# A change to a kernel

A Trainium2 kernel in Tile for eight cores. Each change is traced through the code before it is run; then its result is given, and at the end why.

## The inputs

From the reference program:

~~~python
kernel_name = 'mk_prb_d1_jaxref_r8_ab6775'
_drawn_inputs = setup_float32
def setup_float32(seed: int=0):
    np.random.seed(seed)
    _w = jnp.asarray
    def _L0_attn_setup():
        import jax, jax.numpy as jnp
        import numpy as np
        NUM_HEADS = 16
        PAD_ID = 0.0
        key = jax.random.key(0)
        ks = jax.random.split(key, 9)
        B, T, C = (2, 256, 128)
        x = jax.random.normal(ks[0], (B, T, C), dtype=jnp.float32)
        lim = (6.0 / (C + C)) ** 0.5
        def w(k):
            return jax.random.uniform(k, (C, C), dtype=jnp.float32, minval=-lim, maxval=lim)
        def b(k):
            return jax.random.uniform(k, (C,), dtype=jnp.float32)
        return {'x': x, 'wq_w': w(ks[1]), 'wq_b': b(ks[2]), 'wk_w': w(ks[3]), 'wk_b': b(ks[4]), 'wv_w': w(ks[5]), 'wv_b': b(ks[6]), 'wo_w': w(ks[7]), 'wo_b': b(ks[8])}
    _L0_attn_in = _L0_attn_setup()
    def _L0_ffn_setup():
        import jax, jax.numpy as jnp
        import numpy as np
        N_EXP = 8
        TOP_K = 2
        CAPACITY_FACTOR = 1.25
        key = jax.random.key(0)
        ks = jax.random.split(key, 5)
        B, T, D = (4, 128, 128)
        H = 4 * D
        E = N_EXP
        x = jax.random.normal(ks[0], (B, T, D), jnp.float32)
        gate_w = jax.random.normal(ks[1], (D, E), jnp.float32) * 0.02
        c_fc = jax.random.normal(ks[2], (E, D, H), jnp.float32) * 0.02
        fc_bias = jnp.zeros((E, 1, H), jnp.float32)
        c_proj = jax.random.normal(ks[3], (E, H, D), jnp.float32) * 0.02
        proj_bias = jnp.zeros((E, 1, D), jnp.float32)
        return dict(x=x, gate_w=gate_w, c_fc=c_fc, fc_bias=fc_bias, c_proj=c_proj, proj_bias=proj_bias)
    _L0_ffn_in = _L0_ffn_setup()
    _d = {'L0_attn_x': _L0_attn_in['x'], 'L0_attn_wq_w': _L0_attn_in['wq_w'], 'L0_attn_wq_b': _L0_attn_in['wq_b'], 'L0_attn_wk_w': _L0_attn_in['wk_w'], 'L0_attn_wk_b': _L0_attn_in['wk_b'], 'L0_attn_wv_w': _L0_attn_in['wv_w'], 'L0_attn_wv_b': _L0_attn_in['wv_b'], 'L0_attn_wo_w': _L0_attn_in['wo_w'], 'L0_attn_wo_b': _L0_attn_in['wo_b'], 'L0_ffn_gate_w': _L0_ffn_in['gate_w'], 'L0_ffn_c_fc': _L0_ffn_in['c_fc'], 'L0_ffn_fc_bias': _L0_ffn_in['fc_bias'], 'L0_ffn_c_proj': _L0_ffn_in['c_proj'], 'L0_ffn_proj_bias': _L0_ffn_in['proj_bias']}
    _x0 = _d['L0_attn_x']
    _d['L0_attn_x'] = jax.random.normal(jax.random.fold_in(jax.random.key(0), 1), (8, 512, 128), dtype=_x0.dtype)
    del _x0
    return _d
def setup_float32(seed=0):
    import zlib
    import numpy as np
    out = dict(_drawn_inputs(seed))
    spreads = {'L0_ffn_fc_bias': (0.0, 0.625), 'L0_ffn_proj_bias': (0.0, 0.1)}
    factors = {'L0_attn_wk_b': 8.0}
    for name, (base, spread) in spreads.items():
        noise = np.random.default_rng([zlib.crc32(name.encode()), seed]).standard_normal(out[name].shape)
        drawn = base * np.exp(spread * noise) if base else spread * noise
        out[name] = jnp.asarray(drawn.astype(out[name].dtype))
    for name, factor in factors.items():
        out[name] = (out[name] * factor).astype(out[name].dtype)
    return out
def setup_inputs():
    return {k: jnp.asarray(v).astype(jnp.bfloat16) for k, v in setup_float32(0).items()}
~~~

## The kernel

This version passes the check below.

~~~python
from contextlib import ExitStack
import numpy as np
import concourse.bass as bass
import concourse.tile as tile
from concourse import mybir
from concourse.libnrt import (
    PhysicalAddress,
    get_dma_mask_from_physical,
    logical_to_physical_core_id,
)
F32 = mybir.dt.float32
BF = mybir.dt.bfloat16
U32 = mybir.dt.uint32
F16 = mybir.dt.float16
ALU = mybir.AluOpType
ACTF = mybir.ActivationFunctionType
AX = mybir.AxisListType
ET = mybir.EngineType
GROUPS = [list(range(8))]
ALL = ("core_a", "core_b", "hbm")
C0 = 192
HC = C0 // 2
NS = 8 * C0
def input_shard_spec():
    return {"L0_attn_x": (ALL, None, None)}
def b3(ap, shape, pat, **kw):
    return ap.rearrange(pat, **kw).to_broadcast(shape)
def kernel(tc, ins, outs):
    nc = tc.nc
    x = ins["L0_attn_x"]
    out = outs[0]
    CAP = 1280.0
    SCALE = 8 ** -0.5
    LIM = (80.0 / SCALE) ** 2 / 128
    V_ = nc.vector
    G_ = nc.gpsimd
    A_ = nc.scalar
    T_ = nc.tensor
    lt = np.zeros((8, 8), np.float32)
    for p in range(8):
        lt[p, :p] = 1.0
    lt_dram = nc.inline_tensor(lt, name="lt_tab")
    yd = nc.dram_tensor("yd", [NS, 128], BF)
    with (
        tc.sbuf_pool(name="const", bufs=1) as cp,
        tc.sbuf_pool(name="work", bufs=1) as wp,
        tc.sbuf_pool(name="pp", bufs=5) as pp,
        tc.sbuf_pool(name="hp", bufs=8) as hp,
        tc.psum_pool(name="psS", bufs=2) as psS,
        tc.psum_pool(name="psV", bufs=1) as psV,
        tc.psum_pool(name="psM", bufs=1) as psM,
        tc.psum_pool(name="psG", bufs=2) as psG,
        tc.manual_schedule(),
        ExitStack() as stack,
    ):
        Y = wp.tile([HC, 16, 128], BF, name="Y")
        Yg = wp.tile([128, 2, 4, 128], BF, name="Yg")
        xgT = wp.tile([128, NS], BF, name="xgT")
        fin = [wp.tile([128, 256], BF, name=f"fin{h}") for h in range(2)]
        acc = wp.tile([128, 4, 128], F32, name="acc")
        NG = 12
        units = [("x", n) for n in range(NG)] + [("g", e) for e in range(8)] + [("x", n) for n in range(NG, 32)]
        live = {}
        hs = {}
        pvs = {}
        pvb = {}
        full = set(range(4, 10)) | set(range(17, 32))
        busy = (0, 1)
        def pre_unit(u):
            if u >= len(units):
                return
            kind, n = units[u]
            S = psS.tile([128, 4, 256], F32, name="S", tag="S")
            live[u] = [S, None]
            if kind == "x":
                j, g, kt = n // 8, n % 8 // 4, n % 4
                for i in range(2):
                    if j < 2:
                        q_ = QM[:, :, 128 * j:128 * (j + 1)]
                    else:
                        q_ = QM[:, :, 256:512].rearrange("c i (b p) -> c i b p", p=128)[:, :, :, 64 * (j - 2):64 * (j - 1)]
                    r = slice(32 * (2 * g + i), 32 * (2 * g + i) + 32)
                    So = S[:, 2 * i:2 * i + 2, :].rearrange("p a b -> p (a b)")
                    if n in full:
                        T_.matmul(So, lhsT=KM[2 * g + i][:, 128 * kt:128 * (kt + 1)], rhs=q_, start=True, stop=True)
                    else:
                        T_.matmul(So, lhsT=kb[r, 128 * kt:128 * (kt + 1)], rhs=q_[r], start=True, stop=True)
            else:
                for t in range(4):
                    T_.matmul(S[:, t, 0:C0], lhsT=W1[:, n, t:512:4], rhs=xgT[:, C0 * n:C0 * (n + 1)],
                              start=True, stop=True)
        def act_unit(u):
            kind, n = units[u]
            S = live[u][0]
            if kind == "x":
                P = pp.tile([128, 8, 128], BF, name="P", tag="P")
                A_.activation(P[:].rearrange("p h q -> p (h q)"), S[:].rearrange("p a b -> p (a b)"), ACTF.Exp,
                              scale=SCALE if n else sc0[:])
            else:
                P = hp.tile([128, 4, C0], BF, name="H", tag="H")
                A_.activation(P[:], S[:, :, 0:C0], ACTF.Gelu)
            live[u][1] = P
        def post_unit(u):
            kind, n = units[u]
            P = live.pop(u)[1]
            if kind == "x":
                j, g, kt = n // 8, n % 8 // 4, n % 4
                if n % 8 == 0:
                    pvb[j] = psV.tile([128, 512], F32, name="pv", tag="pv")
                    pvs[j] = pvb[j][:, 0:144].rearrange("p (h d) -> p h d", d=9)
                for i in range(8):
                    h = 8 * g + i
                    T_.matmul(pvs[j][:, h, :], lhsT=P[:, i, :], rhs=V[:, kt, h, :],
                              start=(n % 8 == 0 and i == 0), stop=(kt == 3), skip_group_check=True)
                if u in busy:
                    for i in range(2):
                        T_.matmul(pvb[j][:, 256:496], lhsT=ones[:], rhs=xnT[:, 0:240], start=False, stop=True,
                                  skip_group_check=True)
            else:
                hs[n] = P
        def y_half(q):
            n, hf = q // 2, q % 2
            if not hf:
                pvs["y"] = psG.tile([HC, 2, 128], F32, name="y", tag="g")
            y = pvs["y"]
            for t in range(4):
                T_.matmul(y[:, hf, :], lhsT=hs[n][:, t, HC * hf:HC * (hf + 1)], rhs=W2[:, n, t, :],
                          start=(t == 0), stop=(t == 3))
            if hf:
                V_.tensor_tensor(Y[:, 2 * n:2 * n + 2, :], y[:],
                                 b3(pb[0:HC, n, :], [HC, 2, 128], "p (o d) -> p o d", o=1), op=ALU.add)
            if q % 4 == 3:
                e2 = n // 2
                nc.sync.dma_start(out=yd[4 * HC * e2:4 * HC * (e2 + 1), :].rearrange("(c p) d -> p c d", p=HC),
                                  in_=Y[:, 4 * e2:4 * e2 + 4, :])
        ot = {}
        def fin1(j, half=2):
            pv = pvs[j]
            if half != 1:
                ot[j] = wp.tile([128, 16, 8], BF, name=f"o{j}")
            sl = [slice(0, 8), slice(8, 16), slice(0, 16)][half]
            n = sl.stop - sl.start
            rec = wp.tile([128, 16], F32, name=f"rec{j}{half}")
            V_.reciprocal(rec[:, sl], pv[:, sl, 8])
            V_.tensor_tensor(ot[j][:, sl, :], pv[:, sl, 0:8], b3(rec[:, sl], [128, n, 8], "p (h o) -> p h o", o=1), op=ALU.mult)
        def fin2(j):
            pso = psM.tile([128, 128], BF, name="pso", tag="m")
            T_.transpose(pso[:], ot[j][:].rearrange("p h d -> p (h d)"), ident[:])
            oT = wp.tile([128, 128], BF, name=f"oT{j}")
            V_.tensor_scalar(oT[:], pso[:], colsT[:, 1:2], None, op0=ALU.add)
            ot[j] = oT
        def fin3(j):
            psa = psM.tile([128, 256], F32, name="psa", tag="m")
            if j < 2:
                T_.matmul(psa[:, 0:128], lhsT=ot[j][:], rhs=WT[:, 3, :], start=True, stop=True)
                V_.scalar_tensor_tensor(acc[:, j, :], psa[:, 0:128], good[:], acc[:, j, :], op0=ALU.mult, op1=ALU.add)
            else:
                sl = slice(64 * (j - 2), 64 * (j - 1))
                for b in range(2):
                    T_.matmul(psa[sl, 128 * b:128 * (b + 1)], lhsT=ot[j][:, 64 * b:64 * (b + 1)], rhs=WT[:, 3, :],
                              start=True, stop=True)
                V_.scalar_tensor_tensor(fin[1][sl, :], psa[sl, :], good[sl, :], acc[sl, 2:4, :].rearrange("p j d -> p (j d)"),
                                        op0=ALU.mult, op1=ALU.add)
        eps = cp.tile([128, 1], F32, name="eps")
        V_.memset(eps[:], 1e-5)
        ones = cp.tile([128, 128], BF, name="ones")
        V_.memset(ones[:], 1.0)
        eps4 = cp.tile([128, 4], F32, name="eps4")
        V_.memset(eps4[:], 1e-5)
        mhalf = cp.tile([128, 4], F32, name="mhalf")
        V_.memset(mhalf[:], -0.5)
        scr = cp.tile([128, 1], F32, name="scr")
        A_.activation(scr[:], eps[:], ACTF.Exp)
        def azero(o):
            A_.activation(o, ones[:, 0:1].to_broadcast([128, o.shape[1]]), ACTF.Copy, scale=0.0)
        kb = wp.tile([128, 512], BF, name="kb")
        KM = [wp.tile([128, 512], BF, name=f"KM{r}") for r in range(4)]
        QM = wp.tile([128, 4, 512], BF, name="QM")
        V_.memset(KM[2][:], 0.0)
        V_.memset(KM[3][:], 0.0)
        azero(KM[0][:])
        azero(KM[1][:])
        outbuf = [cp.tile([128, 8, 256], BF, name=f"outbuf{h}") for h in range(2)]
        V_.memset(outbuf[0][:], 0.0)
        azero(outbuf[1][:, 4:8, :].rearrange("p r c -> p (r c)"))
        onesf = cp.tile([128, 128], F32, name="onesf")
        V_.memset(onesf[:], 1.0)
        good = cp.tile([128, 1], F32, name="good")
        V_.memset(good[:], 1.0)
        ident = cp.tile([128, 128], BF, name="ident")
        G_.memset(ident[:], 0.0)
        G_.affine_select(out=ident[:], in_=ident[:], compare_op=ALU.not_equal, fill=1.0, base=0,
                         pattern=[[-1, 128]], channel_multiplier=1)
        hm = cp.tile([128, 16], F32, name="hm")
        G_.memset(hm[:], 1.0)
        G_.affine_select(out=hm[:], in_=hm[:], compare_op=ALU.is_ge, fill=0.0, base=0,
                         pattern=[[-8, 16]], channel_multiplier=1)
        G_.affine_select(out=hm[:], in_=hm[:], compare_op=ALU.is_ge, fill=0.0, base=7,
                         pattern=[[8, 16]], channel_multiplier=-1)
        G_.memset(outbuf[1][:, 0:4, :], 0.0)
        hm4 = cp.tile([128, 4], F32, name="hm4")
        V_.tensor_reduce(hm4[:], hm[:].rearrange("p (r i) -> p i r", i=4), axis=AX.X, op=ALU.add)
        hx = cp.tile([128, 4, 128], BF, name="hx")
        G_.tensor_copy(hx[:], b3(hm4[:], [128, 4, 128], "p (h o) -> p h o", o=1))
        X = cp.tile([128, 4, 128], BF, name="X")
        nc.sync.dma_start(out=X[:], in_=x[:, :, :].rearrange("a (p j) c -> p (a j) c", j=4))
        W4 = [cp.tile([128, 128], BF, name=f"W4{i}") for i in range(4)]
        colb = cp.tile([128, 2], BF, name="colb")
        gw = cp.tile([128, 8], BF, name="gw")
        nc.sync.dma_start(out=W4[0][:], in_=ins["L0_attn_wq_w"][:, :])
        nc.sync.dma_start(out=W4[1][:], in_=ins["L0_attn_wk_w"][:, :])
        nc.sync.dma_start(out=colb[:, 0:1], in_=ins["L0_attn_wq_b"][:].rearrange("(c o) -> c o", o=1))
        nc.sync.dma_start(out=W4[2][:], in_=ins["L0_attn_wv_w"][:, :])
        nc.sync.dma_start(out=gw[:], in_=ins["L0_ffn_gate_w"][:, :])
        nc.sync.dma_start(out=W4[3][:], in_=ins["L0_attn_wo_w"][:, :])
        nc.sync.dma_start(out=colb[:, 1:2], in_=ins["L0_attn_wv_b"][:].rearrange("(c o) -> c o", o=1))
        W1 = cp.tile([128, 8, 512], BF, name="W1")
        W1b = cp.tile([128, 8, 512], BF, name="W1b")
        nc.sync.dma_start(out=W1[127:128, :, :], in_=ins["L0_ffn_fc_bias"][:, :, :].rearrange("e o h -> o e h"))
        for h in range(2):
            sl = slice(4 * h, 4 * h + 4)
            nc.sync.dma_start(out=W1[0:127, sl, :], in_=ins["L0_ffn_c_fc"][sl, 0:127, :].rearrange("e d h -> d e h"))
            nc.sync.dma_start(out=W1b[0:127, sl, :],
                              in_=ins["L0_ffn_c_fc"][sl, 127:128, :].rearrange("e o h -> o e h").broadcast_to([127, 4, 512]))
        px = psS.tile([128, 2, 512], F32, name="px", tag="S")
        pst = psV.tile([128, 4, 128], BF, name="pst", tag="pv")
        pK = psG.tile([128, 512], F32, name="pK", tag="g")
        psw = psG.tile([128, 4, 128], BF, name="psw", tag="g")
        pA = psM.tile([128, 128], F32, name="pA", tag="m")
        st = wp.tile([128, 4, 6], F32, name="st")
        mv = wp.tile([128, 4, 2], F32, name="mv")
        rstd = wp.tile([128, 4], F32, name="rstd")
        ve = wp.tile([128, 4], F32, name="ve")
        xn = wp.tile([128, 4, 128], BF, name="xn")
        xT = wp.tile([128, 512], BF, name="xT")
        xnT = wp.tile([128, 512], BF, name="xnT")
        qT = wp.tile([128, 512], BF, name="qT")
        colsT = cp.tile([128, 2], F32, name="colsT")
        WT = cp.tile([128, 4, 128], BF, name="WT")
        S48 = [128, 4, 8]
        S248 = [128, 2, 4, 8]
        pre = wp.tile(S248, F32, name="pre")
        rsum = wp.tile([128, 16], F32, name="rsum")
        hmR = wp.tile([128, 16], BF, name="hmR")
        sq = wp.tile([128, 512], BF, name="sq")
        junk = wp.tile([128, 64], F32, name="junk")
        viol = wp.tile([128, 2], F32, name="viol")
        sc0 = wp.tile([128, 1], F32, name="sc0")
        ok0 = wp.tile([128, 1], F32, name="ok0")
        hm4s = wp.tile([128, 4], F32, name="hm4s")
        psg = px[:, 1, 0:40].rearrange("p (j e) -> p j e", e=8)
        def rpow(a, b):
            G_.tensor_tensor(ve[:, a:b], mv[:, a:b, 1], eps4[:, a:b], op=ALU.add)
            G_.tensor_tensor(rstd[:, a:b], ve[:, a:b], mhalf[:, a:b], op=ALU.pow)
        def warmup(n, o=pK):
            for _ in range(n):
                T_.matmul(o[:, 0:128], lhsT=ones[:], rhs=ones[:], start=True, stop=True)
        def qmask(i, a, b):
            V_.tensor_scalar(QM[:, i, a:b], qT[:, a:b], hm4s[:, i:i + 1], None, op0=ALU.mult)
        def norm(j, eng=V_):
            eng.tensor_scalar(xn[:, j, :], X[:, j, :], mv[:, j, 0:1], rstd[:, j:j + 1],
                              op0=ALU.subtract, op1=ALU.mult)
            if j < 3:
                T_.transpose(pst[:, j, :], xn[:, j, :], ident[:])
        warmup(17)
        for j in range(4):
            T_.matmul(px[:, 0, 128 * j:128 * (j + 1)], lhsT=X[:, j, :], rhs=ident[:], start=True, stop=True)
        for i in range(2):
            T_.transpose(psw[:, i, :], W4[i][:], ident[:])
        warmup(8)
        V_.bn_stats(st[:, 0, :], X[:, 0, :])
        V_.bn_aggr(mv[:, 0, :], st[:, 0, :])
        rpow(0, 1)
        A_.copy(WT[:, 0:2, :], psw[:, 0:2, :])
        for j in range(1, 4):
            V_.bn_stats(st[:, j, :], X[:, j, :])
        for j in range(1, 4):
            V_.bn_aggr(mv[:, j, :], st[:, j, :])
        rpow(1, 4)
        T_.matmul(px[:, 1, 128:256], lhsT=WT[:, 1, :], rhs=WT[:, 1, :], start=True, stop=True)
        norm(0)
        T_.transpose(psw[:, 2, :], W4[2][:], ident[:])
        warmup(2)
        V_.tensor_copy(colsT[:, 0:1], colb[:, 0:1])
        V_.tensor_reduce(rsum[:], px[:, 1, 128:256].rearrange("p (h d) -> p h d", d=8), axis=AX.X, op=ALU.add,
                         apply_absolute_value=True)
        V_.tensor_copy(xnT[:, 0:128], pst[:, 0, :])
        T_.matmul(pK[:, 0:128], lhsT=WT[:, 1, :], rhs=xnT[:, 0:128], start=True, stop=True)
        T_.matmul(pA[:], lhsT=WT[:, 0, :], rhs=xnT[:, 0:128], start=True, stop=True)
        A_.copy(xT[:], px[:, 0, :])
        for j in range(4):
            T_.matmul(psg[:, j, :], lhsT=xT[:, 128 * j:128 * (j + 1)], rhs=gw[:], start=True, stop=True)
        T_.matmul(psg[:, 4, :], lhsT=ones[:], rhs=gw[:], start=True, stop=True)
        A_.copy(kb[:, 0:128], pK[:, 0:128])
        V_.memset(pre[:, :, 0, :], 0.0)
        V_.tensor_tensor(hmR[:], rsum[:], hm[:], op=ALU.mult)
        norm(1)
        V_.tensor_scalar(qT[:, 0:128], pA[:], colsT[:, 0:1], None, op0=ALU.add)
        lgs = wp.tile([128, 5, 8], F32, name="lgs")
        A_.copy(lgs[:], psg[:])
        A_.activation(sq[:, 0:128], qT[:, 0:128], ACTF.Square)
        T_.transpose(psw[:, 3, :], W4[3][:], ident[:])
        A_.copy(WT[:, 2:4, :], psw[:, 2:4, :])
        norm(2)
        norm(3, G_)
        T_.transpose(pst[:, 3, :], xn[:, 3, :], ident[:])
        lg = wp.tile(S48, F32, name="lg")
        G_.tensor_tensor(lg[:], lgs[:, 4:5, :].to_broadcast(S48), mv[:, :, 0:1].to_broadcast(S48), op=ALU.mult)
        G_.tensor_tensor(lg[:], lgs[:, 0:4, :], lg[:], op=ALU.subtract)
        V_.tensor_tensor(QM[:, :, 0:128], b3(qT[:, 0:128], [128, 4, 128], "p (o q) -> p o q", o=1), hx[:], op=ALU.mult)
        T_.matmul(px[:, 1, 64:80], lhsT=sq[:, 0:128], rhs=hmR[:], start=True, stop=True)
        V_.tensor_scalar(junk[:, 0:16], px[:, 1, 64:80], LIM, 0.0, op0=ALU.is_gt, op1=ALU.add, accum_out=viol[:, 0:1])
        pre_unit(0)
        T_.matmul(px[:, 1, 80:81], lhsT=onesf[:], rhs=viol[:, 0:1], start=True, stop=True)
        km = wp.tile([128, 4], F32, name="km")
        V = wp.tile([128, 4, 16, 9], BF, name="V")
        V_.tensor_copy(xnT[:, 128:512], pst[:, 1:4, :].rearrange("p a b -> p (a b)"))
        T_.matmul(pK[:, 128:512], lhsT=WT[:, 1, :], rhs=xnT[:, 128:512], start=True, stop=True)
        V_.tensor_tensor(km[:], X[:, :, 0], mv[:, :, 0], op=ALU.not_equal)
        V_.tensor_scalar(sc0[:], px[:, 1, 80:81], 0.5, SCALE, op0=ALU.is_lt, op1=ALU.mult)
        V_.tensor_scalar(ok0[:], px[:, 1, 80:81], 0.5, None, op0=ALU.is_lt)
        psq = psG.tile([128, 384], F32, name="psq", tag="g")
        T_.matmul(psq[:], lhsT=WT[:, 0, :], rhs=xnT[:, 128:512], start=True, stop=True)
        def kearly(a, b):
            V_.tensor_scalar(kb[:, a:b], pK[:, a:b], ok0[:], None, op0=ALU.mult)
        kearly(128, 256)
        warmup(5, pA)
        pre_unit(1)
        kearly(256, 512)
        psv = psM.tile([128, 4, 128], F32, name="psv", tag="m")
        for j in range(4):
            T_.matmul(psv[:, j, :], lhsT=xnT[:, 128 * j:128 * (j + 1)], rhs=WT[:, 2, :], start=True, stop=True)
        V_.tensor_scalar(V[:, 0, :, 0:8], psv[:, 0, :].rearrange("p (h d) -> p h d", d=8),
                             km[:, 0:1], None, op0=ALU.mult)
        V_.tensor_copy(V[:, :, :, 8], b3(km[:], [128, 4, 16], "p (j o) -> p j o", o=1))
        def vcols():
            V_.tensor_tensor(V[:, 1:4, :, 0:8], psv[:, 1:4, :].rearrange("p j (h d) -> p j h d", d=8),
                             b3(km[:, 1:4], [128, 3, 16, 8], "p (j h d) -> p j h d", h=1, d=1), op=ALU.mult)
        def route_q():
            V_.tensor_scalar(qT[:, 128:512], psq[:], colsT[:, 0:1], None, op0=ALU.add)
        upper = cp.tile([128, 128], BF, name="upper")
        G_.affine_select(out=upper[:], in_=ones[:], compare_op=ALU.is_gt, fill=0.0, base=0,
                         pattern=[[1, 128]], channel_multiplier=-1)
        iota8 = cp.tile([128, 8], F32, name="iota8")
        G_.iota(iota8[:], pattern=[[1, 8]], base=0, channel_multiplier=0, allow_small_or_imprecise_dtypes=True)
        rowno = cp.tile([128, C0], F16, name="rowno")
        G_.iota(rowno[:], pattern=[[1, C0]], base=1, channel_multiplier=0, allow_small_or_imprecise_dtypes=True)
        bo = cp.tile([128, 128], BF, name="bo")
        nc.sync.dma_start(out=bo[:], in_=ins["L0_attn_wo_b"][:].rearrange("(o c) -> o c", o=1).broadcast_to([128, 128]))
        W2 = cp.tile([128, 8, 4, 128], BF, name="W2")
        nc.sync.dma_start(out=W2[:], in_=ins["L0_ffn_c_proj"][:, :, :].rearrange("e (p t) d -> p e t d", t=4))
        pb = cp.tile([128, 8, 128], BF, name="pb")
        nc.sync.dma_start(out=pb[:], in_=ins["L0_ffn_proj_bias"][:, :, :].rearrange("e o d -> o e d").broadcast_to([128, 8, 128]))
        pid = nc.sync.partition_id()
        ltm = cp.tile([128, 8], F32, name="ltm")
        nc.sync.dma_start(out=ltm[:], in_=lt_dram[bass.ds(pid, 1), :].broadcast_to([128, 8]))
        m8 = wp.tile([128, 4, 8], F32, name="m8")
        i8 = wp.tile([128, 4, 8], U32, name="i8")
        i8f = wp.tile([128, 2, 4], F32, name="i8f")
        oh = wp.tile(S248, F32, name="oh")
        tot = wp.tile([128, 2, 8], BF, name="tot")
        lower = wp.tile([128, 2, 8], F32, name="lower")
        mine = wp.tile([1, 18], F32, name="mine")
        V_.memset(mine[:, 17:18], 0.0)
        slot = wp.tile([128, 2, 4], F32, name="slot")
        vk = wp.tile([128, 2, 4], F32, name="vk")
        gidx = wp.tile([128, 2, 4], U32, name="gidx")
        xs = wp.tile([128, 4, 128], BF, name="xs")
        G = wp.tile([128, 4, NS], BF, name="G")
        ohs = wp.tile(S48, F32, name="ohs")
        rsel = wp.tile(S48, F32, name="rsel")
        keep = wp.tile(S248, F32, name="keep")
        over = wp.tile([1, 8, 9], F32, name="over")
        nbad = wp.tile([1, 1], F32, name="nbad")
        bad = wp.tile([1, 1], U32, name="bad")
        every = wp.tile([1, 8, 18], F32, name="every")
        every16 = wp.tile([1, 8, 18], F16, name="every16")
        onesh = cp.tile([1, 128], F16, name="onesh")
        V_.memset(onesh[:], 1.0)
        dl = wp.tile([128, 4], F32, name="dl")
        ed = wp.tile([128, 4], F32, name="ed")
        wk = wp.tile([128, 2, 4], F32, name="wk")
        wf = wp.tile([128, 2, 4], F32, name="wf")
        def w1_bias(t):
            sl = slice(2 * t, 2 * t + 2)
            G_.tensor_tensor(W1[0:127, sl, :], W1[0:127, sl, :], W1b[0:127, sl, :], op=ALU.subtract)
        for r in (2, 3):
            G_.tensor_copy(KM[r][32 * r:32 * r + 32, :], kb[32 * r:32 * r + 32, :])
        for r in (0, 1):
            G_.tensor_copy(KM[r][32 * r:32 * r + 32, :], kb[32 * r:32 * r + 32, :])
        G_.tensor_copy(xs[:], xn[:])
        G_.memset(xs[:, :, 127:128], 1.0)
        w1_bias(0)
        w1_bias(1)
        def bound_a():
            V_.tensor_tensor(sq[:, 128:320], qT[:, 128:320], qT[:, 128:320], op=ALU.mult)
            V_.tensor_tensor(sq[:, 320:512], qT[:, 320:512], qT[:, 320:512], op=ALU.mult)
        def bound_b():
            pz = psG.tile([128, 64], F32, name="pz", tag="g")
            pvs["pz"] = pz
            for j in range(3):
                T_.matmul(pz[:, 16 * j:16 * (j + 1)], lhsT=sq[:, 128 * (j + 1):128 * (j + 2)], rhs=hmR[:], start=True, stop=True)
            V_.tensor_scalar(junk[:, 16:64], pz[:, 0:48], LIM, viol[:, 0:1], op0=ALU.is_gt, op1=ALU.add, accum_out=viol[:, 1:2])
        def bound_c():
            pz = pvs["pz"]
            T_.matmul(pz[:, 48:49], lhsT=onesf[:], rhs=viol[:, 1:2], start=True, stop=True)
        def bound_d():
            pz = pvs["pz"]
            V_.scalar_tensor_tensor(hm4s[:], pz[:, 48:49].to_broadcast([128, 4]), 0.5, hm4[:], op0=ALU.is_lt, op1=ALU.mult)
            V_.tensor_scalar(mine[:, 8:9], pz[0:1, 48:49], 1000.0, None, op0=ALU.mult)
        def route_m():
            for j in range(4):
                V_.max(m8[:, j, :], lg[:, j, :])
        def route_a():
            V_.tensor_tensor(dl[:], m8[:, :, 1], m8[:, :, 0], op=ALU.subtract)
            for j in range(4):
                V_.max_index(i8[:, j, :], m8[:, j, :], lg[:, j, :])
            V_.tensor_tensor(dl[:], dl[:], rstd[:], op=ALU.mult)
            V_.tensor_copy(i8f[:].rearrange("p k j -> p j k"), i8[:, :, 0:2])
        def route_a2():
            V_.tensor_tensor(oh[:], b3(iota8[:], S248, "p (a b e) -> p a b e", a=1, b=1),
                             b3(i8f[:], S248, "p k (j o) -> p k j o", o=1), op=ALU.is_equal)
            V_.tensor_copy(pre[:, :, 1, :], oh[:, :, 0, :])
            V_.tensor_tensor(pre[:, :, 2, :], oh[:, :, 0, :], oh[:, :, 1, :], op=ALU.add)
            V_.tensor_tensor(ohs[:], oh[:, 0], oh[:, 1], op=ALU.add)
            V_.tensor_tensor(pre[:, :, 3, :], pre[:, :, 2, :], oh[:, :, 2, :], op=ALU.add)
            V_.tensor_tensor(tot[:], pre[:, :, 3, :], oh[:, :, 3, :], op=ALU.add)
        def route_b():
            psc = psM.tile([128, 2, 16], F32, name="psc", tag="m")
            T_.matmul(psc[:, 0, :], lhsT=upper[:], rhs=tot[:].rearrange("p k e -> p (k e)"), start=True, stop=True)
            T_.matmul(psc[:, 1, :], lhsT=ones[:], rhs=tot[:].rearrange("p k e -> p (k e)"), start=True, stop=True)
            bound_d()
            qmask(0, 128, 256)
            V_.tensor_copy(lower[:], psc[:, 0, :].rearrange("p (k e) -> p k e", k=2))
            V_.tensor_copy(mine[:].rearrange("p (k e) -> p k e", k=2)[:, :, 0:8], psc[0:1, 1, :].rearrange("p (k e) -> p k e", k=2))
            V_.tensor_tensor(pre[:], pre[:], b3(lower[:], S248, "p k (o e) -> p k o e", o=1), op=ALU.add)
            qmask(1, 128, 256)
            a48 = wp.tile(S48, F32, name="a48")
            V_.tensor_tensor(a48[:], pre[:, 0], pre[:, 1], op=ALU.add)
            qmask(2, 128, 256)
            qmask(3, 128, 256)
            V_.scalar_tensor_tensor(rsel[:], a48[:], 1.0, ohs[:], op0=ALU.add, op1=ALU.mult)
        def route_c():
            tmp2 = wp.tile(S248, F32, name="tmp2")
            V_.tensor_tensor(tmp2[:], oh[:], b3(rsel[:], S248, "p (o j) e -> p o j e", o=1), op=ALU.mult)
            V_.tensor_reduce(vk[:], tmp2[:], axis=AX.X, op=ALU.add)
            V_.scalar_tensor_tensor(slot[:], i8f[:], float(C0), vk[:], op0=ALU.mult, op1=ALU.add)
            V_.tensor_scalar(vk[:], vk[:], float(C0), None, op0=ALU.is_le)
            V_.scalar_tensor_tensor(gidx[:], slot[:], 1.0, vk[:], op0=ALU.subtract, op1=ALU.mult)
        def hot(t, js=range(4), eng=V_):
            for j in js:
                for e in (2 * t, 2 * t + 1):
                    eng.tensor_scalar(G[:, j, C0 * e:C0 * (e + 1)], rowno[:], rsel[:, j, e:e + 1], None, op0=ALU.is_equal)
        def moe_in(t, js):
            n = 2 * C0
            for j in js:
                if j == 0:
                    pvs["xg"] = psG.tile([128, n], F32, name=f"psxg{t}", tag="g")
                T_.matmul(pvs["xg"][:], lhsT=xs[:, j, :], rhs=G[:, j, n * t:n * (t + 1)], start=(j == 0), stop=(j == 3))
                if j == 3:
                    V_.tensor_copy(xgT[:, n * t:n * (t + 1)], pvs["xg"][:])
        def exchange(cc):
            inc = cc.remote_dma_broadcast_einops(every[:], mine[:], remote_sem=cc.sems[3], repeat="R p f -> S p R f")
            hot(3, (2, 3), eng=G_)
            w1_bias(2)
            w1_bias(3)
            cc.wait_inc(cc.sems[3], inc, acquire=[every[:]])
            G_.tensor_tensor(acc[:], X[:], b3(bo[:], [128, 4, 128], "p (o c) -> p o c", o=1), op=ALU.add)
        def weights_a():
            A_.activation(ed[:], dl[:], ACTF.Exp)
        def weights_b():
            V_.tensor_scalar(wk[:, 1, :], ed[:], 1.0, None, op0=ALU.add)
            V_.reciprocal(wk[:, 0, :], wk[:, 1, :])
            V_.tensor_tensor(wk[:, 1, :], wk[:, 0, :], ed[:], op=ALU.mult)
            pse = psM.tile([128, 8, 18], F32, name="pse", tag="m")
            T_.matmul(pse[:].rearrange("p r e -> p (r e)"), lhsT=onesh[:], rhs=every16[:].rearrange("p r e -> p (r e)"),
                      start=True, stop=True)
            cnt = wp.tile([128, 8, 18], F32, name="cnt")
            V_.tensor_tensor(cnt[:], pse[:], b3(ltm[:], [128, 8, 18], "p (r o) -> p r o", o=1), op=ALU.mult)
            base9 = wp.tile([128, 2, 9], F32, name="base")
            base = base9[:, :, 0:8]
            V_.tensor_reduce(base9[:].rearrange("p k e -> p (k e)"), cnt[:].rearrange("p r e -> p e r"), axis=AX.X, op=ALU.add)
            tot1 = wp.tile([128, 8], F32, name="tot1")
            V_.tensor_reduce(tot1[:], pse[:, :, 0:8].rearrange("p r e -> p e r"), axis=AX.X, op=ALU.add)
            V_.tensor_tensor(base9[:, 1, 0:8], base9[:, 1, 0:8], tot1[:], op=ALU.add)
            V_.tensor_tensor(keep[:], pre[:], b3(base, S248, "p k (o e) -> p k o e", o=1), op=ALU.add)
            V_.tensor_scalar(keep[:], keep[:], CAP, None, op0=ALU.is_lt)
            V_.tensor_tensor(keep[:], keep[:], oh[:], op=ALU.mult)
            V_.tensor_reduce(wf[:], keep[:], axis=AX.X, op=ALU.add)
            V_.tensor_tensor(wf[:], wf[:], wk[:], op=ALU.mult)
            V_.scalar_tensor_tensor(wf[:], wf[:], good[:], vk[:], op0=ALU.mult, op1=ALU.mult)
        def check():
            V_.tensor_copy(colsT[:, 1:2], colb[:, 1:2])
            V_.tensor_tensor(over[:], every[:, :, 0:9], every[:, :, 9:18], op=ALU.add)
            V_.tensor_scalar(over[:], over[:], C0 + 0.5, 0.0, op0=ALU.is_gt, op1=ALU.add, accum_out=nbad[:])
            V_.tensor_copy(every16[:], every[:])
            V_.tensor_scalar(bad[:], nbad[:], 0.5, None, op0=ALU.is_gt)
        def fallback():
            flag = nc.values_load(bad[0:1, 0:1], min_val=0, max_val=1)
            with tc.If(flag == 1, preferred_fallthrough_block=False):
                weights_b()
                wt = wp.tile(S48, F32, name="wt")
                for k in range(2):
                    V_.tensor_tensor(keep[:, k], keep[:, k], b3(wk[:, k, :], S48, "p (j o) -> p j o", o=1), op=ALU.mult)
                V_.tensor_tensor(wt[:], keep[:, 0], keep[:, 1], op=ALU.add)
                V_.memset(good[:], 0.0)
                V_.tensor_tensor(acc[:], X[:], b3(bo[:], [128, 4, 128], "p (o c) -> p o c", o=1), op=ALU.add)
                pen = wp.tile([128, 4], F32, name="pen")
                V_.tensor_scalar(pen[:], km[:], 1.0, 1e30, op0=ALU.subtract, op1=ALU.mult)
                D = wp.tile([128, 4, 128], BF, name="D")
                for j in range(4):
                    V_.tensor_scalar(D[:, j, :], ident[:], pen[:, j:j + 1], None, op0=ALU.mult)
                pT = psG.tile([128, 4, 128], BF, name="pT", tag="g")
                for j in range(4):
                    T_.transpose(pT[:, j, :], xs[:, j, :], ident[:])
                xsT = wp.tile([128, 512], BF, name="xsT")
                V_.tensor_copy(xsT[:], pT[:].rearrange("p j t -> p (j t)"))
                KS = wp.tile([128, 4, 512], BF, name="KS")
                QS = wp.tile([128, 4, 512], BF, name="QS")
                O = wp.tile([128, 4, 4, 4, 8], BF, name="OS")
                V5 = V[:].rearrange("p t (r i) d -> p t r i d", i=4)
                pk = psG.tile([128, 512], F32, name="pk", tag="g")
                T_.matmul(pk[:], lhsT=WT[:, 1, :], rhs=xnT[:], start=True, stop=True)
                pq = psG.tile([128, 512], F32, name="pq", tag="g")
                T_.matmul(pq[:], lhsT=WT[:, 0, :], rhs=xnT[:], start=True, stop=True)
                qb = wp.tile([128, 512], BF, name="qb")
                V_.tensor_scalar(qb[:], pq[:], colsT[:, 0:1], None, op0=ALU.add)
                V_.memset(KS[:], 0.0)
                for r in range(4):
                    V_.tensor_copy(KS[32 * r:32 * r + 32, r, :], pk[32 * r:32 * r + 32, :])
                    V_.tensor_scalar(QS[:, r, :], qb[:], hm4[:, r:r + 1], None, op0=ALU.mult)
                with tc.For_i(0, 4, 1) as r, tc.For_i(0, 4, 1) as j:
                    for i in range(4):
                        S = psG.tile([128, 512], F32, name="Sg", tag="g")
                        T_.matmul(S[:], lhsT=QS[:, i, bass.ds(j * 128, 128)], rhs=KS[:, bass.ds(r, 1), :].rearrange("p o k -> p (o k)"),
                                  start=True, stop=False)
                        T_.matmul(S[:], lhsT=ones[:], rhs=D[:].rearrange("p j t -> p (j t)"), start=False, stop=True)
                        m = wp.tile([128, 2], F32, name="ms")
                        den = wp.tile([128, 1], F32, name="dens")
                        V_.tensor_reduce(m[:, 0:1], S[:], axis=AX.X, op=ALU.max)
                        V_.tensor_scalar(m[:, 1:2], m[:, 0:1], -SCALE, None, op0=ALU.mult)
                        P = wp.tile([128, 512], BF, name="Ps")
                        A_.activation(P[:], S[:], ACTF.Exp, bias=m[:, 1:2], scale=SCALE, accum_out=den[:])
                        pP = psG.tile([128, 4, 128], BF, name="pP", tag="g")
                        for kt in range(4):
                            T_.transpose(pP[:, kt, :], P[:, 128 * kt:128 * (kt + 1)], ident[:])
                        PT = wp.tile([128, 4, 128], BF, name="PTs")
                        V_.tensor_copy(PT[:], pP[:])
                        po = psM.tile([128, 8], F32, name="po", tag="m")
                        for kt in range(4):
                            T_.matmul(po[:], lhsT=PT[:, kt, :], rhs=V5[:, kt, bass.ds(r, 1), i, 0:8].rearrange("p o d -> p (o d)"),
                                      start=(kt == 0), stop=(kt == 3))
                        V_.reciprocal(den[:], den[:])
                        V_.tensor_scalar(O[:, bass.ds(j, 1), bass.ds(r, 1), i, :].rearrange("p a b d -> p (a b d)"),
                                         po[:], den[:], None, op0=ALU.mult)
                for j in range(4):
                    pso = psM.tile([128, 128], BF, name="pso", tag="m")
                    T_.transpose(pso[:], O[:, j].rearrange("p r i d -> p (r i d)"), ident[:])
                    oT = wp.tile([128, 128], BF, name="oTs")
                    V_.tensor_scalar(oT[:], pso[:], colsT[:, 1:2], None, op0=ALU.add)
                    psa = psM.tile([128, 128], F32, name="psa", tag="m")
                    T_.matmul(psa[:], lhsT=oT[:], rhs=WT[:, 3, :], start=True, stop=True)
                    V_.tensor_tensor(acc[:, j, :], acc[:, j, :], psa[:], op=ALU.add)
                with tc.For_i(0, 8, 1) as e:
                    H = wp.tile([128, 4, 512], BF, name="Hs")
                    for t in range(4):
                        S = psG.tile([128, 512], F32, name="Sg", tag="g")
                        T_.matmul(S[:], lhsT=W1[:, bass.ds(e, 1), t:512:4].rearrange("p o h -> p (o h)"), rhs=xsT[:],
                                  start=True, stop=True)
                        A_.activation(H[:, t, :], S[:], ACTF.Gelu)
                    for j in range(4):
                        py = psG.tile([128, 128], F32, name="py", tag="g")
                        for t in range(4):
                            T_.matmul(py[:], lhsT=H[:, t, 128 * j:128 * (j + 1)],
                                      rhs=W2[:, bass.ds(e, 1), t, :].rearrange("p o d -> p (o d)"), start=(t == 0), stop=(t == 3))
                        yt = wp.tile([128, 128], F32, name="yt")
                        V_.tensor_tensor(yt[:], py[:], pb[:, bass.ds(e, 1), :].rearrange("p o d -> p (o d)"), op=ALU.add)
                        V_.scalar_tensor_tensor(acc[:, j, :], yt[:], wt[:, j, bass.ds(e, 1)], acc[:, j, :], op0=ALU.mult, op1=ALU.add)
        def gather():
            for j in range(4):
                for k in range(2):
                    G_.indirect_dma_start(Yg[:, k, j, :], None, yd[:, :],
                                          bass.IndirectOffsetOnAxis(gidx[:, k, j:j + 1], 0))
        def combine(j, last):
            V_.scalar_tensor_tensor(acc[:, j, :], Yg[:, 0, j, :], wf[:, 0, j:j + 1], acc[:, j, :], op0=ALU.mult, op1=ALU.add)
            o_ = fin[j // 2][:, 128 * (j % 2):128 * (j % 2 + 1)] if last else acc[:, j, :]
            V_.scalar_tensor_tensor(o_, Yg[:, 1, j, :], wf[:, 1, j:j + 1], acc[:, j, :], op0=ALU.mult, op1=ALU.add)
        def ship(h):
            b = min(h, 1)
            sl = [slice(0, 128), slice(0, 64), slice(64, 128)][h]
            for arm in tc.SwitchCoreId([ET.Pool], n=256):
                r = arm.logical % 8
                src = logical_to_physical_core_id(arm.logical, arm.node_id_4, trn_type="TRN2")
                dst = logical_to_physical_core_id(arm.logical - r, arm.node_id_4, trn_type="TRN2")
                pa = PhysicalAddress.from_phys(dst)
                cc.remote_dma(outbuf[b][sl, r, :], fin[b][sl, :], remote_sem=cc.sems[h], pid=pa.pnc,
                              routing_id=arm.pa.rid, dma_engine_mask=get_dma_mask_from_physical(src, dst))
                if r == 0:
                    n = 0
                    for rr in range(8):
                        s2 = logical_to_physical_core_id(arm.logical + rr, arm.node_id_4, trn_type="TRN2")
                        n += bin(get_dma_mask_from_physical(s2, dst)).count("1")
                    cc.wait_inc(cc.sems[h], n, acquire=[outbuf[b][sl, :, :]])
            ov = out[:, :, :].rearrange("r (p q) c -> p r (q c)", p=128)
            nc.sync.dma_start(out=ov[sl, :, 256 * b:256 * (b + 1)], in_=outbuf[b][sl, :, :])
        route_q()
        bound_a()
        vcols()
        cc = stack.enter_context(tc.collective(replica_groups=GROUPS, sems=4,
                                               shared_outs=[every[:], outbuf[0][:], outbuf[1][:]]))
        xu = {n: u for u, (k, n) in enumerate(units) if k == "x"}
        gu = {n: u for u, (k, n) in enumerate(units) if k == "g"}
        hooks = {}
        LAG = 4
        def at(u, f, *a):
            hooks.setdefault(u, []).append((f, a))
        at(0, route_m)
        at(1, bound_b)
        at(1, route_a)
        at(1, route_a2)
        early = {3: [(bound_c, ())], 4: [(route_b, ())]}
        at(4, hot, 0)
        at(5, exchange, cc)
        at(5, hot, 1, (0,))
        at(7, fin1, 0)
        at(7, hot, 1, (1, 2, 3))
        at(7, moe_in, 0, (0, 1))
        early[8] = [(moe_in, (0, (2, 3)))]
        at(8, hot, 2)
        at(9, moe_in, 1, (0, 1))
        at(9, hot, 3, (0, 1))
        at(10, moe_in, 1, (2, 3))
        at(11, moe_in, 2, range(4))
        at(12, moe_in, 3, (0, 1))
        at(13, moe_in, 3, (2, 3))
        at(gu[4], lambda: [qmask(i, 256, 512) for i in range(4)])
        at(gu[7] + 5, fin2, 0)
        at(gu[7] + 6, fin3, 0)
        at(6, weights_a)
        at(gu[2], route_c)
        at(xu[15], fin1, 1)
        at(gu[7] + 7, fin2, 1)
        at(gu[7] + 8, fin3, 1)
        at(xu[23], fin1, 2)
        at(xu[23] + 2, fin2, 2)
        at(gu[7] + 9, weights_b)
        at(gu[1], check)
        last = len(units) - 1
        at(last - 5, combine, 0, True)
        at(last - 4, combine, 1, True)
        at(last - 4, ship, 0)
        at(last - 3, fin1, 3, 0)
        at(last - 3, combine, 2, False)
        at(last - 2, combine, 3, False)
        at(last - 2, fin3, 2)
        at(last - 1, ship, 1)
        q = 0
        for u, n in ((2, 1), (3, 1), (4, 1), (5, 2), (6, 3), (7, 4), (8, 1), (9, 1), (10, 1), (11, 1)):
            for _ in range(n):
                at(gu[0] + u, y_half, q)
                q += 1
        at(gu[0] + u, gather)
        for u in range(len(units)):
            act_unit(u)
            if u == gu[7]:
                fallback()
            pre_unit(u + 2)
            for f, a_ in early.get(u, []):
                f(*a_)
            if u > LAG:
                post_unit(u)
            elif u:
                post_unit(u - 1)
            if u == LAG:
                post_unit(u)
            for f, a_ in hooks.get(u, []):
                f(*a_)
        fin1(3, 1)
        fin2(3)
        fin3(3)
        ship(2)
~~~

## The check

Each version is built for the chip and then run in the instruction-level simulator with its race detector on. The run must end, and the outputs must be finite and agree with the reference within bounds. A version can fail by a data race, a semaphore race, a deadlock, NaN or inf, wrong values, a read of memory that it has not written, or a refusal by the build. The simulator fills memory that was never written with NaN and refuses most reads of bytes that still belong to an earlier tile. Tile gives a tile its slot at its first write; tiles of one tag take their slots in the order in which the code first writes them, while other ready work may be reordered; a deadlock over slots is found when the kernel is built. The race detector takes semaphore waits and drains, with what follows from them, as order. Queue order serves between TensorE's matmuls and transposes, except in the row-tile case below; on another engine it does not order a compute instruction's write after an earlier compute instruction's read, whatever the distance. It also counts as data races, when nothing orders them, two engines on one PSUM bank and 32-partition quadrant, reads included; two matmuls from different row tiles of one tiling mode into one bank and quadrant; and two Pool instructions in which different Q7 cores both read or both write the same 16 partitions, the cores being counted from each operand's start partition. A wait on an engine's compute instruction covers its earlier compute instructions. Most reads of SBUF or PSUM bytes last written under another tensor's name are refused, padding included.

## Change 1, to the kernel above

~~~diff
--- before.py
+++ after.py
@@ -46,39 +46,51 @@
         tc.sbuf_pool(name="work", bufs=1) as wp,
         tc.sbuf_pool(name="pp", bufs=5) as pp,
         tc.sbuf_pool(name="hp", bufs=8) as hp,
-        tc.psum_pool(name="psS", bufs=2) as psS,
+        tc.sbuf_pool(name="pl", bufs=3) as pl,
         tc.psum_pool(name="psV", bufs=1) as psV,
         tc.psum_pool(name="psM", bufs=1) as psM,
-        tc.psum_pool(name="psG", bufs=2) as psG,
         tc.manual_schedule(),
         ExitStack() as stack,
+        ExitStack() as late,
+        ExitStack() as banks,
     ):
+        psG = banks.enter_context(tc.psum_pool(name="psG", bufs=2))
+        psS = banks.enter_context(tc.psum_pool(name="psS", bufs=2))
         Y = wp.tile([HC, 16, 128], BF, name="Y")
         Yg = wp.tile([128, 2, 4, 128], BF, name="Yg")
         xgT = wp.tile([128, NS], BF, name="xgT")
         fin = [wp.tile([128, 256], BF, name=f"fin{h}") for h in range(2)]
         acc = wp.tile([128, 4, 128], F32, name="acc")
-        NG = 12
-        units = [("x", n) for n in range(NG)] + [("g", e) for e in range(8)] + [("x", n) for n in range(NG, 32)]
+        NG, NL = 12, 17
+        units = [("x", n) for n in range(NG)] + [("g", e) for e in range(8)] + [("x", n) for n in range(NG, NL)]
+        thirds = [(n // 8, 2 * (n % 8 // 4) + i, n % 4) for n in range(NL, 32) for i in range(2)]
+        units += [("l", k) for k in range(len(thirds) // 3)]
         live = {}
         hs = {}
         pvs = {}
         pvb = {}
         full = set(range(4, 10)) | set(range(17, 32))
         busy = (0, 1)
+        def queries(j):
+            if j < 2:
+                return QM[:, :, 128 * j:128 * (j + 1)]
+            return QM[:, :, 256:512].rearrange("c i (b p) -> c i b p", p=128)[:, :, :, 64 * (j - 2):64 * (j - 1)]
         def pre_unit(u):
             if u >= len(units):
                 return
             kind, n = units[u]
+            if kind == "l":
+                S = pvs["L"].tile([128, 3, 512], F32, name="L", tag="L")
+                live[u] = [S, None]
+                for b, (j, r, kt) in enumerate(thirds[3 * n:3 * n + 3]):
+                    T_.matmul(S[:, b, :], lhsT=KM[r][:, 128 * kt:128 * (kt + 1)], rhs=queries(j), start=True, stop=True)
+                return
             S = psS.tile([128, 4, 256], F32, name="S", tag="S")
             live[u] = [S, None]
             if kind == "x":
                 j, g, kt = n // 8, n % 8 // 4, n % 4
                 for i in range(2):
-                    if j < 2:
-                        q_ = QM[:, :, 128 * j:128 * (j + 1)]
-                    else:
-                        q_ = QM[:, :, 256:512].rearrange("c i (b p) -> c i b p", p=128)[:, :, :, 64 * (j - 2):64 * (j - 1)]
+                    q_ = queries(j)
                     r = slice(32 * (2 * g + i), 32 * (2 * g + i) + 32)
                     So = S[:, 2 * i:2 * i + 2, :].rearrange("p a b -> p (a b)")
                     if n in full:
@@ -96,6 +108,9 @@
                 P = pp.tile([128, 8, 128], BF, name="P", tag="P")
                 A_.activation(P[:].rearrange("p h q -> p (h q)"), S[:].rearrange("p a b -> p (a b)"), ACTF.Exp,
                               scale=SCALE if n else sc0[:])
+            elif kind == "l":
+                P = pl.tile([128, 12, 128], BF, name="PL", tag="PL")
+                A_.activation(P[:].rearrange("p h q -> p (h q)"), S[:].rearrange("p b k -> p (b k)"), ACTF.Exp, scale=SCALE)
             else:
                 P = hp.tile([128, 4, C0], BF, name="H", tag="H")
                 A_.activation(P[:], S[:, :, 0:C0], ACTF.Gelu)
@@ -103,7 +118,19 @@
         def post_unit(u):
             kind, n = units[u]
             P = live.pop(u)[1]
-            if kind == "x":
+            if kind == "l":
+                for b, (j, r, kt) in enumerate(thirds[3 * n:3 * n + 3]):
+                    if j not in pvs:
+                        fin1(j - 1)
+                        pvb[j] = psV.tile([128, 512], F32, name="pv", tag="pv")
+                        pvs[j] = pvb[j][:, 0:144].rearrange("p (h d) -> p h d", d=9)
+                        first = True
+                    else:
+                        first = False
+                    for i in range(4):
+                        T_.matmul(pvs[j][:, 4 * r + i, :], lhsT=P[:, 4 * b + i, :], rhs=V[:, kt, 4 * r + i, :],
+                                  start=(first and i == 0), stop=(kt == 3), skip_group_check=True)
+            elif kind == "x":
                 j, g, kt = n // 8, n % 8 // 4, n % 4
                 if n % 8 == 0:
                     pvb[j] = psV.tile([128, 512], F32, name="pv", tag="pv")
@@ -641,29 +668,33 @@
         at(xu[15], fin1, 1)
         at(gu[7] + 7, fin2, 1)
         at(gu[7] + 8, fin3, 1)
-        at(xu[23], fin1, 2)
-        at(xu[23] + 2, fin2, 2)
         at(gu[7] + 9, weights_b)
         at(gu[1], check)
-        last = len(units) - 1
-        at(last - 5, combine, 0, True)
-        at(last - 4, combine, 1, True)
-        at(last - 4, ship, 0)
-        at(last - 3, fin1, 3, 0)
-        at(last - 3, combine, 2, False)
-        at(last - 2, combine, 3, False)
-        at(last - 2, fin3, 2)
-        at(last - 1, ship, 1)
+        l0 = len(units) - len(thirds) // 3
+        at(l0 + 5, fin2, 2)
+        at(l0 + 5, combine, 0, True)
+        at(l0 + 6, combine, 1, True)
+        at(l0 + 6, ship, 0)
+        at(l0 + 7, fin1, 3, 0)
+        at(l0 + 7, combine, 2, False)
+        at(l0 + 8, combine, 3, False)
+        at(l0 + 8, fin3, 2)
+        at(l0 + 8, ship, 1)
         q = 0
-        for u, n in ((2, 1), (3, 1), (4, 1), (5, 2), (6, 3), (7, 4), (8, 1), (9, 1), (10, 1), (11, 1)):
+        for u, n in ((2, 1), (3, 1), (4, 1), (5, 2), (6, 3), (7, 4), (8, 1), (9, 1), (10, 2)):
             for _ in range(n):
                 at(gu[0] + u, y_half, q)
                 q += 1
         at(gu[0] + u, gather)
         for u in range(len(units)):
-            act_unit(u)
+            if u != l0 - 1:
+                act_unit(u)
             if u == gu[7]:
                 fallback()
+            if u == l0 - 2:
+                act_unit(u + 1)
+                banks.close()
+                pvs["L"] = late.enter_context(tc.psum_pool(name="psL", bufs=2))
             pre_unit(u + 2)
             for f, a_ in early.get(u, []):
                 f(*a_)
~~~

### Trace

1. Hunks in order.
 - (a) Pools: a new SBUF pool `pl` with 3 buffers. `psG` and `psS` move into the ExitStack `banks`, opened after `psV` and `psM`. A further stack `late` is added.
 - (b) Units: `NL = 17`, `thirds`, and units of kind "l".
 - (c) `queries(j)` and an "l" branch in `pre_unit`, with PSUM tile `L` of [128,3,512] F32.
 - (d) An "l" branch in `act_unit`, tile `PL` of [128,12,128] BF.
 - (e) An "l" branch in `post_unit`, which calls `fin1(j - 1)` and takes the next `pv`.
 - (f) Hooks are rebased on `l0`, and the `fin1`/`fin2` hooks tied to `xu[23]` are gone.
 - (g) `y_half` counts change and `gather` comes one unit earlier.
 - (h) `act_unit(l0 - 1)` is advanced, `banks` is closed and `psL` is opened.

2. Unit numbering. x 0..11 are u=0..11, g is u=12..19, and x 12..16 are u=20..24. `thirds` covers 15 values of n, two entries each, so 30 entries and 10 "l" units at u=25..34. `l0` = 35 - 10 = 25, and 30 divides by 3 with nothing dropped.

3. PSUM capacity. Before the close, psV has 1 bank, psM 1, psG 2 and psS 2×2 = 4, together 8. After the close, psV and psM keep 2. One `L` tile is 3·512·4 = 6 KiB, which is 3 banks, and two tiles take 6. The total is again 8. The closed pools were the last PSUM pools opened and close as psS, then psG, so their space is one stretch of six banks.

4. Does anything use psG or psS after the close at u = l0 - 2 = 23? `pre_unit(24)` runs at u=22 and is the last `psS.tile`. At u=23, `pre_unit(25)` is kind "l" and uses `pvs["L"]`, set on the line before. In the unit loop, psG tiles are taken by `bound_b`, `moe_in` up to u=13, `fallback` at u=19 and `y_half`. The y counts are 1+1+1+2+3+4+1+1+2 = 16, the last two at u=22. Later hooks `fin2`, `fin3` and `weights_b` take psM. Nothing late remains.

5. Are the old tiles' readers issued before the close? S of unit 23 is read by `act_unit(23)` at the top of u=23. S of unit 24 is read by the explicit `act_unit(u + 1)` before `banks.close()`. `live[24]` exists from u=22, and `if u != l0 - 1` prevents a second activation. The last `y` is read by the Vector add in `y_half` at u=22. So every access precedes the release point.
 With six banks from bank 2 on, L slot 0 would cover banks 2-4 and slot 1 banks 5-7, crossing the old y tiles and both S slots. TensorE then writes where ScalarE and VectorE just read. These are tracked tiles, whose releases depend on all their accessors, and new tiles in the freed space have to wait for them. The waited instructions are all written before the first matmul into `L` and need nothing from it, so no cycle arises.

6. SBUF. `PL` is 12·128·2 = 3 KiB, three of them 9 KiB. The large residents are G 12 KiB, hp 12, pp 10, W1, W1b and W2 8 each, outbufs 8, Y, KM and QM 4 each, and fallback tiles near 20. The whole stays roughly near 130-140 KiB, far under 208.

7. Score matmuls, first trip k=0: entries (2,0,1), (2,1,1), (2,0,2). Each writes `S[:, b, :]`, 512 fp32, exactly one bank. lhsT is `KM[r]` on 128 partitions, rhs `queries(2)` is [128,4,2,64] = 512 columns. KM[r] is nonzero only in rows 32r..32r+31, so column block i gives head 4r+i. The old head for (g, i') was 8g+4i'+m with r = 2g+i', the same number. QM columns 256:512 are written by `qmask` at u=16, and KM at setup. All three banks are written with start=True before the activation reads 1536 elements, under the 4K limit for PSUM.

8. PV matmuls. `P[:, 4 * b + i, :]` pairs with `V[:, kt, 4 * r + i, :]` and column `4r+i`. For j=2, `post_unit(24)` (n=16) opens the bank with start at i=0; kt=0 for heads 0..7 comes there, and kt=1.. from thirds. `fin1(1)` sits at xu[15] = 23, before the slot is taken again. Heads 8..15 begin at n=20 and meet clear bits, so they overwrite.
 Index 14 is (3,0,0): k=4, b=2, u=29. Entries 0..13 are all of j=2, already issued. There `3 not in pvs` holds, `fin1(2)` reads the complete bank, then a new pv tile is written with start on its first matmul only. Later entries set `first = False`. With one psV slot, the new tile waits only on `fin1(2)`, issued before it.

9. Half finish of j=3. `fin1(3, 0)` at u=32 needs heads 0..7, that is n=24..27, indices 14..21. Index 21 is k=7, b=0, in unit 32, whose `post_unit` precedes the hooks. Heads 0..7 are complete. Indices 22..23 add heads 8..15 to the bank; the Vector read and TensorE writes share it, and Tile serialises pairs of engines on one bank. The final `fin1(3, 1)` comes after u=34 has issued k=9, indices 27..29.

10. Tail order. `fin2(0)` 24, `fin3(0)` 25, `fin2(1)` 26, `fin3(1)` 27, `weights_b` 28. `fin2(2)` at 30 follows `fin1(2)` at 29. `combine(0)` at 30 and `combine(1)` at 31 precede `ship(0)` in the hook list. At 33 the order is `combine(3)`, `fin3(2)`, `ship(1)`, so fin[1] rows 0..63 see both acc columns complete. `fin3(3)` then fills rows 64..127 before `ship(2)`. Semaphores 0, 1, 2 keep one use each.

11. Gather. Query q=15 triggers the last `yd` store at u=22, then `gather` is issued. hs[7] comes from `post_unit(19)`. The DRAM dependence is tracked, and `gidx` is from u=14. `Yg` is first read at u=30.

12. P slots. `act_unit(24)` precedes `post_unit(23)`, so two P tiles are live out of five. `PL` is used in its own unit, one or two live out of three.

13. Exit order: `banks` is already empty, `late` closes psL, then `stack` closes the collective, then psM and psV. This nests properly.

14. Weighing: no fault followed. The riskiest access is the first `L` write over banks of closed pools; `act_unit(u + 1)` before `banks.close()` together with tracked releases closes it. What remains is how the builder treats a pool closed and another opened under manual scheduling, which the printed lines do not contradict. The forecast is a pass.

Verdict before the run: it passes the check (chance of passing: 85 in 100).

### Result

The version passed the check.

## Why change 1 passed

A near version deadlocked:

~~~text
concourse.bass_interp.DeadlockException: Deadlock detected!
Core 0, ins I-1118, BassTilePoolBoundary (release boundary of pool psG) from kernel.py::696 deadlocked waiting for instruction I-1138, InstMatmult from kernel.py::154 to complete in instruction I-1118
Core 0, ins I-1118, BassTilePoolBoundary (release boundary of pool psG) from kernel.py::696 deadlocked waiting for instruction I-1139, InstMatmult from kernel.py::154 to complete in instruction I-1118
Core 0, ins I-1118, BassTilePoolBoundary (release boundary of pool psG) from kernel.py::696 deadlocked waiting for instruction I-1142, InstTensorTensor from kernel.py::157 to complete in instruction I-1118
[cut]
~~~

From that version to this one:

~~~diff
--- before.py
+++ after.py
@@ -682,5 +682,5 @@
         at(l0 + 8, ship, 1)
         q = 0
-        for u, n in ((2, 1), (3, 1), (4, 1), (5, 2), (6, 3), (7, 4), (8, 1), (9, 1), (10, 1), (11, 1)):
+        for u, n in ((2, 1), (3, 1), (4, 1), (5, 2), (6, 3), (7, 4), (8, 1), (9, 1), (10, 2)):
             for _ in range(n):
                 at(gu[0] + u, y_half, q)
~~~

The place most likely to break is the point where six PSUM banks change owner. At u = 23 (`u == l0 - 2`) the loop runs `act_unit(u + 1)`, then `banks.close()`, then opens `psL`; the hooks of u = 23 run after that. TensorE's accesses to `psG` or `psS` tiles must therefore be written before `pre_unit(25)`'s matmuls into `L`; here every access is written before the close.

For `psS`, unit 24's scores are written at u = 22, and the advanced `act_unit(u + 1)` reads them before the close. For `psG`, the counts ending in `(10, 2)` put `y_half` 14 and 15 both at u = 12 + 10 = 22.

The near version ended in `(10, 1), (11, 1)`. Its `y_half(14)` took the `y` tile at u = 22, but the matmuls of `y_half(15)` and the Vector add came at u = 23, after the close. The message fits: "release boundary of pool psG", I-1118, waits for I-1138, I-1139 and the InstTensorTensor I-1142, all with later ids. Counted from the diff's hunk headers, line 696 is `banks.close()`, line 154 the matmul of `y_half` and line 157 its Vector add, and `y_half(15)` is the only such call written after the close.

The deciding rule: a pool's release boundary waits for every accessor of its tiles, as the message shows, so under `manual_schedule` an accessor written on an engine behind that engine's write to a new pool in the freed banks, here TensorE's matmuls into `L` in `pre_unit(25)`, closes a cycle. `psL` fits because 2 + 6 banks make the 8 of the PSUM page.

On a chip. No chip run of this version is shown, and a pass in the simulator leaves that open.

The trace in hindsight. Steps 4 and 5 decided it: they set the last `y_half` pair at u = 22 and unit 24's activation before `banks.close()`. The recounts hold: 16 halves, 30 entries, 10 units, `l0` = 25, 8 banks.

A false step is step 8: "the new tile waits only on `fin1(2)`". A release depends on all accessors, so the new `pv` tile also waits for the matmuls into the old one; all are issued earlier, so no cycle follows.

Step 6's total is an estimate, not a sum. Step 14 left open how the builder treats a pool closed and another opened under manual scheduling; the pass settles that for this order, and the near run shows it fails when TensorE's accesses to a closed pool's tile come behind its matmuls into the new pool.

To carry over. When a change closes a tile pool partway through a hand-scheduled loop, list every access to that pool's tiles by loop trip, including the second half of a tile taken a trip earlier. Check that each is issued before the close, remembering whether hooks run before or after it.
